# Uneven placement of row-maxima pieces and an earlier RMS scaling in phase 1; relocated ones-row fills and later head-softmax steps in phase 2

A Trainium2 kernel in raw Bass, reviewed for correctness before it was run.

## The reference

~~~python
import numpy as np
import jax
import jax.numpy as jnp
def _softmax(x, axis=-1):
    return jax.nn.softmax(x, axis=axis)
def _gelu(x):
    return jax.nn.gelu(x, approximate=True)
def _silu(x):
    return jax.nn.silu(x)
def _sigmoid(x):
    return jax.nn.sigmoid(x)
def _layernorm(x, axis=-1, eps=1e-05):
    m = jnp.mean(x, axis=axis, keepdims=True)
    v = jnp.var(x, axis=axis, keepdims=True)
    return (x - m) / jnp.sqrt(v + eps)
def _scatter_add(tgt, idx, src, axis=0):
    return tgt.at[idx].add(src)
def _segment_sum(src, seg, n):
    return jax.ops.segment_sum(src, seg, n)
kernel_name = 'mk_prb_d1_jaxref_r4_2c641e'
def setup_inputs(seed: int=0):
    np.random.seed(seed)
    _w = jnp.asarray
    def _L0_attn_setup():
        import jax, jax.numpy as jnp
        import numpy as np
        D_MODEL = 256
        N_HEADS = 16
        D_K = D_MODEL // N_HEADS
        BASE = 10000.0
        def _rope(x):
            S = x.shape[1]
            freqs = BASE ** (-(jnp.arange(0, D_K, 2, dtype=jnp.float32) / D_MODEL))
            angles = jnp.arange(S, dtype=jnp.float32)[:, None] * freqs[None, :]
            cos = jnp.cos(angles)[None, :, None, :]
            sin = jnp.sin(angles)[None, :, None, :]
            xe, xo = (x[..., 0::2], x[..., 1::2])
            x1 = xe * cos - xo * sin
            x2 = xe * sin + xo * cos
            return jnp.stack([x1, x2], axis=-1).reshape(x.shape)
        key = jax.random.key(seed)
        ks = jax.random.split(key, 7)
        B, S = (4, 1024)
        scale = 1.0 / np.sqrt(D_MODEL)
        return {'x': jax.random.normal(ks[0], (B, S, D_MODEL), jnp.float32), 'Wq': jax.random.normal(ks[1], (D_MODEL, D_MODEL), jnp.float32) * scale, 'bq': jnp.zeros((D_MODEL,), jnp.float32), 'Wk': jax.random.normal(ks[2], (D_MODEL, D_MODEL), jnp.float32) * scale, 'bk': jnp.zeros((D_MODEL,), jnp.float32), 'Wv': jax.random.normal(ks[3], (D_MODEL, D_MODEL), jnp.float32) * scale, 'bv': jnp.zeros((D_MODEL,), jnp.float32)}
    _L0_attn_in = _L0_attn_setup()
    def _L0_ffn_setup():
        import jax, jax.numpy as jnp
        import numpy as np
        EMB = 256
        HEADS = 16
        SEQ = 512
        LATENT = 128
        N_EXP = 8
        TOP_K = 2
        EXP_DIM = 512
        BATCH = 2
        EPS = 1e-06
        def _rmsnorm(x, g):
            return x * jax.lax.rsqrt(jnp.mean(x * x, axis=-1, keepdims=True) + EPS) * g
        def _mla(h, Wq, Wdkv, Wuk, Wuv, Wo):
            B, S, D = h.shape
            hd = D // HEADS
            q = (h @ Wq).reshape(B, S, HEADS, hd)
            c = h @ Wdkv
            k = (c @ Wuk).reshape(B, S, HEADS, hd)
            v = (c @ Wuv).reshape(B, S, HEADS, hd)
            scores = jnp.einsum('bqhd,bkhd->bhqk', q, k) / jnp.sqrt(jnp.asarray(hd, h.dtype))
            causal = jnp.tril(jnp.ones((S, S), bool))
            scores = jnp.where(causal, scores, jnp.asarray(-1000000000.0, h.dtype))
            a = jax.nn.softmax(scores, axis=-1)
            out = jnp.einsum('bhqk,bkhd->bqhd', a, v).reshape(B, S, D)
            return out @ Wo
        def _moe(h, gate_w, w1, w2):
            B, S, D = h.shape
            t = h.reshape(B * S, D)
            logits = t @ gate_w
            top_v, top_i = jax.lax.top_k(logits, TOP_K)
            gates = jax.nn.softmax(top_v, axis=-1)
            T = t.shape[0]
            combine = jnp.zeros((T, N_EXP), t.dtype).at[jnp.arange(T)[:, None], top_i].add(gates)
            hid = jax.nn.silu(jnp.einsum('td,edh->teh', t, w1))
            ye = jnp.einsum('teh,ehd->ted', hid, w2)
            out = jnp.einsum('te,ted->td', combine, ye)
            return out.reshape(B, S, D)
        key = jax.random.key(seed)
        ks = jax.random.split(key, 12)
        s = 0.02
        return {'x': jax.random.normal(ks[0], (BATCH, SEQ, EMB), jnp.float32), 'g1': jnp.ones((EMB,), jnp.float32), 'Wq': jax.random.normal(ks[1], (EMB, EMB), jnp.float32) * s, 'Wdkv': jax.random.normal(ks[2], (EMB, LATENT), jnp.float32) * s, 'Wuk': jax.random.normal(ks[3], (LATENT, EMB), jnp.float32) * s, 'Wuv': jax.random.normal(ks[4], (LATENT, EMB), jnp.float32) * s, 'Wo': jax.random.normal(ks[5], (EMB, EMB), jnp.float32) * s, 'g2': jnp.ones((EMB,), jnp.float32), 'gate_w': jax.random.normal(ks[6], (EMB, N_EXP), jnp.float32) * s, 'w1': jax.random.normal(ks[7], (N_EXP, EMB, EXP_DIM), jnp.float32) * s, 'w2': jax.random.normal(ks[8], (N_EXP, EXP_DIM, EMB), jnp.float32) * s}
    _L0_ffn_in = _L0_ffn_setup()
    _d = {'L0_attn_x': _L0_attn_in['x'], 'L0_attn_Wq': _L0_attn_in['Wq'], 'L0_attn_bq': _L0_attn_in['bq'], 'L0_attn_Wk': _L0_attn_in['Wk'], 'L0_attn_bk': _L0_attn_in['bk'], 'L0_attn_Wv': _L0_attn_in['Wv'], 'L0_attn_bv': _L0_attn_in['bv'], 'L0_ffn_g1': _L0_ffn_in['g1'], 'L0_ffn_Wq': _L0_ffn_in['Wq'], 'L0_ffn_Wdkv': _L0_ffn_in['Wdkv'], 'L0_ffn_Wuk': _L0_ffn_in['Wuk'], 'L0_ffn_Wuv': _L0_ffn_in['Wuv'], 'L0_ffn_Wo': _L0_ffn_in['Wo'], 'L0_ffn_g2': _L0_ffn_in['g2'], 'L0_ffn_gate_w': _L0_ffn_in['gate_w'], 'L0_ffn_w1': _L0_ffn_in['w1'], 'L0_ffn_w2': _L0_ffn_in['w2']}
    _x0 = _d['L0_attn_x']
    _d['L0_attn_x'] = jax.random.normal(jax.random.fold_in(jax.random.key(seed), 1), (4, 2048, 256), dtype=_x0.dtype)
    del _x0
    return _d
def reference(L0_attn_x, L0_attn_Wq, L0_attn_bq, L0_attn_Wk, L0_attn_bk, L0_attn_Wv, L0_attn_bv, L0_ffn_g1, L0_ffn_Wq, L0_ffn_Wdkv, L0_ffn_Wuk, L0_ffn_Wuv, L0_ffn_Wo, L0_ffn_g2, L0_ffn_gate_w, L0_ffn_w1, L0_ffn_w2):
    def _L0_attn_ref(x, Wq, bq, Wk, bk, Wv, bv):
        import jax, jax.numpy as jnp
        import numpy as np
        D_MODEL = 256
        N_HEADS = 16
        D_K = D_MODEL // N_HEADS
        BASE = 10000.0
        def _rope(x):
            S = x.shape[1]
            freqs = BASE ** (-(jnp.arange(0, D_K, 2, dtype=jnp.float32) / D_MODEL))
            angles = jnp.arange(S, dtype=jnp.float32)[:, None] * freqs[None, :]
            cos = jnp.cos(angles)[None, :, None, :]
            sin = jnp.sin(angles)[None, :, None, :]
            xe, xo = (x[..., 0::2], x[..., 1::2])
            x1 = xe * cos - xo * sin
            x2 = xe * sin + xo * cos
            return jnp.stack([x1, x2], axis=-1).reshape(x.shape)
        B, S, D = x.shape
        Q = (x @ Wq + bq).reshape(B, S, N_HEADS, D_K)
        K = (x @ Wk + bk).reshape(B, S, N_HEADS, D_K)
        V = (x @ Wv + bv).reshape(B, S, N_HEADS, D_K)
        Q = _rope(Q)
        K = _rope(K)
        score = jnp.einsum('bsid,bsjd->bsij', Q, K) / jnp.sqrt(jnp.float32(D_K))
        attn = jax.nn.softmax(score, axis=-1)
        out = jnp.einsum('bsij,bsjd->bsid', attn, V)
        return out.reshape(B, S, D)
    def _L0_ffn_ref(x, g1, Wq, Wdkv, Wuk, Wuv, Wo, g2, gate_w, w1, w2):
        import jax, jax.numpy as jnp
        import numpy as np
        EMB = 256
        HEADS = 16
        SEQ = 512
        LATENT = 128
        N_EXP = 8
        TOP_K = 2
        EXP_DIM = 512
        BATCH = 2
        EPS = 1e-06
        def _rmsnorm(x, g):
            return x * jax.lax.rsqrt(jnp.mean(x * x, axis=-1, keepdims=True) + EPS) * g
        def _mla(h, Wq, Wdkv, Wuk, Wuv, Wo):
            B, S, D = h.shape
            hd = D // HEADS
            q = (h @ Wq).reshape(B, S, HEADS, hd)
            c = h @ Wdkv
            k = (c @ Wuk).reshape(B, S, HEADS, hd)
            v = (c @ Wuv).reshape(B, S, HEADS, hd)
            scores = jnp.einsum('bqhd,bkhd->bhqk', q, k) / jnp.sqrt(jnp.asarray(hd, h.dtype))
            causal = jnp.tril(jnp.ones((S, S), bool))
            scores = jnp.where(causal, scores, jnp.asarray(-1000000000.0, h.dtype))
            a = jax.nn.softmax(scores, axis=-1)
            out = jnp.einsum('bhqk,bkhd->bqhd', a, v).reshape(B, S, D)
            return out @ Wo
        def _moe(h, gate_w, w1, w2):
            B, S, D = h.shape
            t = h.reshape(B * S, D)
            logits = t @ gate_w
            top_v, top_i = jax.lax.top_k(logits, TOP_K)
            gates = jax.nn.softmax(top_v, axis=-1)
            T = t.shape[0]
            combine = jnp.zeros((T, N_EXP), t.dtype).at[jnp.arange(T)[:, None], top_i].add(gates)
            hid = jax.nn.silu(jnp.einsum('td,edh->teh', t, w1))
            ye = jnp.einsum('teh,ehd->ted', hid, w2)
            out = jnp.einsum('te,ted->td', combine, ye)
            return out.reshape(B, S, D)
        x = x + _mla(_rmsnorm(x, g1), Wq, Wdkv, Wuk, Wuv, Wo)
        x = x + _moe(_rmsnorm(x, g2), gate_w, w1, w2)
        return x
    x = L0_attn_x
    xn = _layernorm(x, axis=-1)
    x = x + _L0_attn_ref(xn, L0_attn_Wq, L0_attn_bq, L0_attn_Wk, L0_attn_bk, L0_attn_Wv, L0_attn_bv) + _L0_ffn_ref(xn, L0_ffn_g1, L0_ffn_Wq, L0_ffn_Wdkv, L0_ffn_Wuk, L0_ffn_Wuv, L0_ffn_Wo, L0_ffn_g2, L0_ffn_gate_w, L0_ffn_w1, L0_ffn_w2)
    return x
_drawn_inputs = setup_inputs
def setup_inputs(seed=0):
    import zlib
    import numpy as np
    out = dict(_drawn_inputs(seed))
    spreads = {'L0_attn_bq': (0.0, 2.0),
     'L0_attn_bk': (0.0, 2.0),
     'L0_attn_bv': (0.0, 2.0),
     'L0_ffn_g1': (1.0, 0.6),
     'L0_ffn_g2': (1.0, 0.6)}
    factors = {'L0_ffn_Wq': 8.0,
     'L0_ffn_Wdkv': 8.0,
     'L0_ffn_Wuk': 8.0,
     'L0_ffn_Wuv': 8.0,
     'L0_ffn_Wo': 8.0,
     'L0_attn_Wq': 2.96,
     'L0_attn_Wk': 2.903,
     'L0_ffn_gate_w': 8.0,
     'L0_ffn_w1': 8.0,
     'L0_ffn_w2': 8.0}
    for name, (base, spread) in spreads.items():
        noise = np.random.default_rng([zlib.crc32(name.encode()), seed]).standard_normal(out[name].shape)
        drawn = base * np.exp(spread * noise) if base else spread * noise
        out[name] = jnp.asarray(drawn.astype(out[name].dtype))
    for name, factor in factors.items():
        out[name] = (out[name] * factor).astype(out[name].dtype)
    return out
~~~

## The kernel before

This version passed the check below.

Parts that the change does not touch are left out, as marked.

~~~python
from contextlib import ExitStack
import concourse.bass as bass
from concourse import mybir
F32 = mybir.dt.float32
BF16 = mybir.dt.bfloat16
U32 = mybir.dt.uint32
ALU = mybir.AluOpType
ACT = mybir.ActivationFunctionType
AX_X = mybir.AxisListType.X
P = 128
B, S, D = 4, 2048, 256
T = B * S
H, DH = 16, 16
L = 128
E, F = 8, 512
KD = D // P
CT = 512
TT = CT // P
NC = S // CT
HG = 4
NG = H // HG
VW = 32
EPS_LN, EPS_RMS = 1e-5, 1e-6
KT = S // P
BIG = 1e30
Q_PART = (0, 0, 1, 1, 0, 2)
K_PART = (0, 1, 0, 1, 2, 0)
SPLIT = DH * len(Q_PART)
ROWS = SPLIT + 2
HEAD_PIECES = [(i, pc, min(CT, (i + 1) * P - pc * CT)) for i in range(KT) for pc in range(i // TT + 1)]
N_LOAD = 16 * (2 * len(Q_PART) + 2)
HEAD_BLOCKS = 2 * B * NG
def wait_apart(eng, sem, value, apart):
    eng.wait_ge(sem, value)
    eng.sem_inc(apart, 1)
def load_unit(sp, qk_heads, v_units, n, q6, k6, vg, loaded):
    for g, (a, k) in enumerate(zip(Q_PART, K_PART)):
        sp.dma_start(q6[g * DH:(g + 1) * DH, :, :],
                     qk_heads[0, a, bass.ds(n * HG, HG), :, :].rearrange("h d t -> d h t")).then_inc(loaded, 16)
        sp.dma_start(k6[g * DH:(g + 1) * DH, :, :],
                     qk_heads[1, k, bass.ds(n * HG, HG), :, :].rearrange("h d t -> d h t")).then_inc(loaded, 16)
    for i in range(2):
        half = slice(i * S // 2, (i + 1) * S // 2)
        sp.dma_start(vg[:, i * KT // 2:(i + 1) * KT // 2, :],
                     v_units[bass.ds(n, 1), half, :].rearrange("a (k p) v -> p (a k) v", p=P)).then_inc(loaded, 16)
def row_piece(nc, out, q6, k6, h, piece, ident_b, mask_q):
    i, pc, width = piece
    diagonal = pc == i // TT
    last = nc.tensor.matmul(out[:, 0:width], q6[0:SPLIT, h, i * P:(i + 1) * P], k6[0:SPLIT, h, pc * CT:pc * CT + width],
                            start=True, stop=not diagonal)
    if diagonal:
        last = nc.tensor.matmul(out[:, width - P:width], ident_b[:, :], mask_q[:, :], start=False, stop=True)
    return last
def phase1_project(nc, x_v, w, xn_v, qk_parts, v_dram, head_qkv, qk_heads, v_units, q6, k6, vg):
    with ExitStack() as ctx:
        sb = lambda name, shape, dt=F32: ctx.enter_context(nc.sbuf_tensor(name, shape, dt))
        sem = lambda name: ctx.enter_context(nc.semaphore(name))
        bank = lambda name: ctx.enter_context(nc.psum_tensor(name, [P, CT], F32))
# ... lines 59 to 94 left out
        heads_ps = ctx.enter_context(nc.psum_tensor("p1_heads_ps", [P, 2 * CT], F32))
# ... lines 96 to 116 left out
        part0_done = sem("p1_part0_done")
        rest_done = sem("p1_rest_done")
        part1_done = sem("p1_part1_done")
        part2_done = sem("p1_part2_done")
        c_done = sem("p1_c_done")
        cT_done = sem("p1_cT_done")
        v_done = sem("p1_v_done")
        vx_done = sem("p1_vx_done")
        xn_stored = [sem(f"p1_xn_stored{s}") for s in range(2)]
        parts_stored = [sem(f"p1_parts_stored{s}") for s in range(2)]
        vx_stored = [sem(f"p1_vx_stored{s}") for s in range(2)]
        apart = sem("p1_apart")
        unit_loaded = sem("p1_unit_loaded")
        row_scored = sem("p1_row_scored")
        row_free = sem("p1_row_free")
        maxima_steps = sem("p1_maxima_steps")
        maxima_transposed = sem("p1_maxima_transposed")
        maxima_stored = sem("p1_maxima_stored")
        block = ctx.enter_context(nc.Block())
        QUIET = B // 2
        assert HG == 2 * (B - QUIET)
        def chunks(eng, body):
            with eng.Fori(0, QUIET) as b:
                for c in range(NC):
                    body(b, c, NC * b + c, True)
            for b in range(QUIET, B):
                for c in range(NC):
                    body(b, c, NC * b + c, b < B - 1 or c < NC - 1)
        SPOTS = 10
        def pieces_beside(b, c, spot):
            if not isinstance(b, int) or b < QUIET:
                return []
            part = len(HEAD_PIECES) // NC
            beside = [(h, piece) for h in (2 * (b - QUIET), 2 * (b - QUIET) + 1) for piece in HEAD_PIECES[c * part:(c + 1) * part]]
            first = len(beside) * (NC * (b - QUIET) + c)
            cut = slice(spot * len(beside) // SPOTS, (spot + 1) * len(beside) // SPOTS)
            return [(first + k, *beside[k]) for k in range(len(beside))[cut]]
        def uses(b, c):
            return (NC // 2) * b + c // 2
        @block.sync
        def _(sp):
            for c in range(2):
                sp.dma_start(x[:, c, :, :], x_v[0, c]).then_inc(x_loaded[c], 16)
            sp.dma_start(wq[:, :, :], w["ffn_Wq"].rearrange("(k p) n -> p k n", p=P)).then_inc(w_loaded, 16)
            sp.dma_start(wdkv[:, :, :], w["ffn_Wdkv"].rearrange("(k p) n -> p k n", p=P)).then_inc(w_loaded, 16)
            sp.dma_start(wuk[:, :], w["ffn_Wuk"]).then_inc(w_loaded, 16)
            sp.dma_start(wuv[:, :], w["ffn_Wuv"]).then_inc(w_loaded, 16)
            with nc.allow_non_contiguous_dma(reason="256 gains, once"):
                sp.dma_start(g1[:, :], w["ffn_g1"].rearrange("(k p) -> p k", p=P)).then_inc(w_loaded, 16)
            for i, name in enumerate(("q", "k", "v")):
                sp.dma_start(wh[:, :, i, :], w[f"attn_W{name}"].rearrange("(k p) n -> p k n", p=P)).then_inc(w_loaded, 16)
                sp.dma_start(bh[:, i, :], w[f"attn_b{name}"].partition_broadcast(P)).then_inc(w_loaded, 16)
# ... lines 169 to 178 left out
            load_x(0, 2)
            def body(b, c, n, follows):
                s = c % 2
                store_parts(b, c, n, 0)
                store_parts(b, c, n, 1)
                if follows:
                    store_xn(*((b, c + 1) if c + 1 < NC else (b + 1, 0)), n + 1)
                    if c + 3 < NC:
# ... lines 187 to 200 left out
            for s in range(2):
                wait_apart(sp, parts_stored[s], 16 * 4 * NC // 2, apart)
                wait_apart(sp, vx_stored[s], 16 * NG * NC // 2, apart)
            load_unit(sp, qk_heads, v_units, 0, q6, k6, vg, unit_loaded)
            with sp.Fori(1, B - 1) as b:
                for c in range(NC):
# ... lines 207 to 209 left out
            wait_apart(sp, maxima_steps, 3, apart)
            for k, part in enumerate((neg_hi, neg_lo)):
                sp.dma_start(q6[SPLIT + k:SPLIT + k + 1, :, :].rearrange("a h (i p) -> a (h i) p", p=P),
                             part[:, :]).then_inc(maxima_stored, 16)
            for s in range(2):
                wait_apart(sp, xn_stored[s], 16 * B * NC // 2, apart)
# ... lines 216 to 221 left out
        def _(pool):
# ... lines 223 to 252 left out
                wait_apart(pool, part1_done, 4 * n + j + 1, apart)
                nc.gpsimd.tensor_tensor(parts[:, s, j, 2, :], rest[:, j, :], parts[:, s, j, 1, :],
                                        ALU.subtract).then_inc(part2_done, 1)
            inverse_std(0)
            inverse_rms(0, 0)
            def body(b, c, n, follows):
                if follows:
                    inverse_std(n + 1)
                lower_parts(n, c % 2, 0)
                if follows:
                    inverse_rms(n + 1, (c + 1) % 2)
                lower_parts(n, c % 2, 1)
                lower_parts(n, c % 2, 2)
                lower_parts(n, c % 2, 3)
            chunks(pool, body)
        @block.vector
        def _(dve):
            dve.sem_inc(rest_done, 2)
            dve.sem_inc(row_free, 2)
            def moments(n, s, u):
                dve.wait_ge(x_loaded[s], 16 * (u + 1))
                for t in range(TT):
                    last = nc.vector.bn_stats(stats[:, t, :], x[:, s, t, :])
                last.then_inc(stats_done, 1)
                wait_apart(dve, stats_done, n + 1, apart)
                for t in range(TT):
                    last = nc.vector.bn_aggr(mv[:, t, :], stats[:, t, :])
                last.then_inc(mv_done, 1)
            def normalise(n, s, u):
                dve.wait_ge(rstd_done, n + 1)
                dve.wait_ge(xn_stored[s], 16 * u)
# ... lines 284 to 286 left out
                last.then_inc(xn_done, 1)
            def scale_rms(n, s):
                dve.wait_ge(rrms_done, n + 1)
                dve.wait_ge(t_done, KD * n)
# ... lines 291 to 293 left out
            def subtract_part0(n, s, j):
                dve.wait_ge(part0_done, 4 * n + j + 1)
                dve.wait_ge(part2_done, 4 * n)
                nc.vector.tensor_tensor(rest[:, j, :], qk_ps[j % 2][:, :], parts[:, s, j, 0, :],
                                        ALU.subtract).then_inc(rest_done, 1)
            def reduce_pieces(b, c, spot):
                for m, h, (i, pc, width) in pieces_beside(b, c, spot):
                    dve.wait_ge(row_scored, m + 1)
                    nc.vector.tensor_reduce(piece_max[:, h * KT + i, pc:pc + 1], row_ps[m % 2][:, 0:width], AX_X,
# ... lines 303 to 319 left out
            normalise(0, 0, 0)
            scale_rms(0, 0)
            dve.wait_ge(w_scaled, 1)
            def body(b, c, n, follows):
                s, s1 = c % 2, (c + 1) % 2
                u, u1 = uses(b, c), uses(b, c + 1)
                if follows:
                    moments(n + 1, s1, u1)
                reduce_pieces(b, c, 0)
                subtract_part0(n, s, 0)
                reduce_pieces(b, c, 1)
                take_heads(n, s, u, 0)
                reduce_pieces(b, c, 2)
                if follows:
                    normalise(n + 1, s1, u1)
                subtract_part0(n, s, 1)
                reduce_pieces(b, c, 3)
                reduce_pieces(b, c, 4)
                take_heads(n, s, u, 1)
                reduce_pieces(b, c, 5)
                take_heads(n, s, u, 2)
                reduce_pieces(b, c, 6)
                if follows:
                    scale_rms(n + 1, s1)
                subtract_part0(n, s, 2)
                reduce_pieces(b, c, 7)
                subtract_part0(n, s, 3)
                take_heads(n, s, u, 3)
                reduce_pieces(b, c, 8)
                reduce_pieces(b, c, 9)
            chunks(dve, body)
            dve.wait_ge(row_free, 2 + HG * len(HEAD_PIECES))
            nc.vector.tensor_reduce(neg_max[:, 0:HG * KT], piece_max[:, :, :], AX_X, ALU.max, negate=True
                                    ).then_inc(maxima_steps, 1)
            dve.wait_ge(maxima_transposed, 1)
            nc.vector.tensor_copy(neg_hi[:, :], t_ps[0:HG * KT, 0:P]).then_inc(maxima_steps, 1)
            dve.wait_ge(maxima_steps, 2)
            nc.vector.tensor_tensor(neg_lo[:, :], t_ps[0:HG * KT, 0:P], neg_hi[:, :], ALU.subtract).then_inc(maxima_steps, 1)
        @block.scalar
        def _(act):
# ... lines 360 to 374 left out
            for k in range(KD):
                copy_hT(0, 0, k)
            def body(b, c, n, follows):
                s = c % 2
                part0(b, c, n, s, 0)
                if follows:
                    squares(n + 1, (c + 1) % 2)
                part0(b, c, n, s, 1)
# ... lines 383 to 388 left out
                for i in range(2):
                    if follows:
                        act.wait_ge(heads_done, TT * n)
                        copy_hT(n + 1, (c + 1) % 2, i)
# ... lines 393 to 397 left out
        def _(pe):
            def transpose_h(n, k):
# ... lines 400 to 403 left out
                last.then_inc(t_done, 1)
            def score_pieces(b, c, spot):
                for m, head, piece in pieces_beside(b, c, spot):
                    if m == 0:
                        pe.wait_ge(unit_loaded, N_LOAD)
                    pe.wait_ge(row_free, m + 1)
                    row_piece(nc, row_ps[m % 2], q6, k6, head, piece, ident_b, mask_q).then_inc(row_scored, 1)
            def values(n, i):
                pe.wait_ge(vx_done, 2 * n + i)
# ... lines 413 to 439 left out
            pe.wait_ge(w_scaled, 1)
            def body(b, c, n, follows):
                s = c % 2
                pe.wait_ge(hT_done, KD * n + KD)
# ... lines 444 to 460 left out
                keys(n, 1)
                if follows:
                    transpose_h(n + 1, 0)
                values(n, 0)
                score_pieces(b, c, 7)
                head_rows(n, s, 3)
                score_pieces(b, c, 8)
                if follows:
                    transpose_h(n + 1, 1)
                score_pieces(b, c, 9)
# ... lines 471 to 475 left out
def phase2_attend(nc, qk_heads, v_units, o_dram, head_qkv, attn_rows, first_operands):
    UNITS = HEAD_BLOCKS // 2
    assert UNITS == B * NG
    STEPS = [(c, kt) for c in range(NC) for kt in range(TT * (c + 1))]
    N_STEP = len(STEPS)
    LAST = [max(i for i, (c, _) in enumerate(STEPS) if c == cc) for cc in range(NC)]
    PIECES = [(hh, *piece) for hh in range(HG) for piece in HEAD_PIECES]
    N_PIECE = len(PIECES)
    SLOTS = 3
    RING = 3
    LAG = 2
    AHEAD = 3
# ... lines 488 to 490 left out
    PIECES_BY = [sum(sum(piece_cost[:m + 1]) * sum(step_cost) <= sum(step_cost[:i + 1]) * sum(piece_cost)
                     for m in range(N_PIECE)) for i in range(N_STEP)]
    assert PIECES_BY[N_STEP - AHEAD - 1] == N_PIECE
    with ExitStack() as ctx:
        sb = lambda name, shape, dt=F32: ctx.enter_context(nc.sbuf_tensor(name, shape, dt))
        sem = lambda name: ctx.enter_context(nc.semaphore(name))
# ... lines 497 to 499 left out
        mask_k = sb("p2_mask_k", [P, P], BF16)
        q6 = [first_operands["q6"]] + [sb(f"p2_q6_{s}", [ROWS, HG, S], BF16) for s in range(1, SLOTS)]
        k6 = [first_operands["k6"]] + [sb(f"p2_k6_{s}", [ROWS, HG, S], BF16) for s in range(1, SLOTS)]
        vg = [first_operands["vg"]] + [sb(f"p2_vg_{s}", [P, KT, HG * VW]) for s in range(1, SLOTS)]
        probs = sb("p2_probs", [P, 2 * (LAG + 1), 2, CT])
        piece_max = sb("p2_piece_max", [P, HG * KT, NC])
# ... lines 506 to 520 left out
        ring_ps = [ctx.enter_context(nc.psum_tensor(f"p2_ring{i}", [P, CT], F32)) for i in range(RING)]
        st_ps = [ctx.enter_context(nc.psum_tensor(f"p2_st{i}", [P, 2, CT], F32)) for i in range(2)]
        pv_ps = ctx.enter_context(nc.psum_tensor("p2_pv", [P, CT], F32))
        consts = sem("p2_consts")
        loaded = [sem(f"p2_loaded{s}") for s in range(SLOTS)]
        ring_filled = sem("p2_ring_filled")
        ring_free = sem("p2_ring_free")
        neg_max_done = sem("p2_neg_max_done")
        neg_hi_done = sem("p2_neg_hi_done")
        neg_rows_done = sem("p2_neg_rows_done")
        neg_stored = sem("p2_neg_stored")
        st_scored = sem("p2_st_scored")
        probs_done = sem("p2_probs_done")
        pv_done = sem("p2_pv_done")
        pv_copied = sem("p2_pv_copied")
        inv_done = sem("p2_inv_done")
        o_done = sem("p2_o_done")
        head_loaded = [sem(f"p2_head_loaded{s}") for s in range(2)]
        head_steps = sem("p2_head_steps")
        head_scored = sem("p2_head_scored")
        head_max_done = sem("p2_head_max_done")
        head_shifted = sem("p2_head_shifted")
        head_probs_done = sem("p2_head_probs_done")
        head_done = sem("p2_head_done")
        head_stored = [sem(f"p2_head_stored{s}") for s in range(2)]
        o_stored = [sem(f"p2_o_stored{s}") for s in range(2)]
        apart = sem("p2_apart")
        block = ctx.enter_context(nc.Block())
        SHIFT_AT = (1, 8)
        def turn_of(s, i):
            return (N_STEP * s + i) % (LAG + 1)
        assert SLOTS * N_STEP % (LAG + 1) == 0
        unit_items = []
        for i in range(N_STEP):
            unit_items += [("piece", m) for m in range(PIECES_BY[i - 1] if i else 0, PIECES_BY[i])]
            unit_items += [("o", c) for c in range(NC - 1) if i == LAST[c] + LAG + 1]
            unit_items += [("maxima", 0)] if i == N_STEP - AHEAD + 1 else []
        unit_items.append(("o", NC - 1))
        last_items = [item for item in unit_items if item[0] == "o"]
        assert len(unit_items) % RING == 0
        def ring_item(n, has_next, what, k):
            r = (unit_items if has_next else last_items).index((what, k))
            return len(unit_items) * n + r, r % RING
        def units(eng, body):
            with eng.Fori(0, (UNITS - 1) // SLOTS) as j:
                for s in range(SLOTS):
                    body(SLOTS * j + s, s, True, j)
            body(UNITS - 1, (UNITS - 1) % SLOTS, False, (UNITS - 1) // SLOTS)
        def next_round(j, s):
            return j + (s + 1) // SLOTS
        def load(sp, n, s):
            load_unit(sp, qk_heads, v_units, n, q6[s], k6[s], vg[s], loaded[s])
        @block.sync
        def _(sp):
            def store_neg_rows(n, s):
                wait_apart(sp, neg_rows_done, n + 1, apart)
                for r, part in enumerate((neg_hi, neg_lo)):
                    sp.dma_start(q6[s][SPLIT + r:SPLIT + r + 1, :, :].rearrange("a h (i p) -> a (h i) p", p=P),
                                 part[:, :]).then_inc(neg_stored, 16)
            def store_o(n, c):
                wait_apart(sp, o_done, NC * n + c + 1, apart)
# ... lines 582 to 586 left out
            def body(n, s, loads, has_next):
                if loads:
                    wait_apart(sp, pv_done, LAG + 1 + N_STEP * n, apart)
                    load(sp, n + 2, (s + 2) % SLOTS)
                for c in range(NC - 1):
                    store_o(n, c)
                if has_next:
                    store_neg_rows(n + 1, (s + 1) % SLOTS)
                store_o(n, NC - 1)
            rounds = (UNITS - 2) // SLOTS
            with sp.Fori(0, rounds) as j:
                for s in range(SLOTS):
                    body(SLOTS * j + s, s, True, True)
            for n in range(SLOTS * rounds, UNITS):
                body(n, n % SLOTS, n + 2 < UNITS, n + 1 < UNITS)
            for s in range(2):
                wait_apart(sp, o_stored[s], 16 * UNITS * NC // 2, apart)
        @block.gpsimd
        def _(pool):
            nc.gpsimd.memset(ident[:, :], 0.0)
            nc.gpsimd.memset(ident_b[:, :], 0.0)
            nc.gpsimd.memset(mask_q[:, :], 0.0)
            nc.gpsimd.memset(mask_k[:, :], 0.0)
            nc.gpsimd.memset(neg_max[:, :], 0.0)
            nc.gpsimd.memset(piece_max[:, :, :], -3e38).then_inc(consts, 1)
            wait_apart(pool, consts, 1, apart)
            for m in (ident, ident_b):
                nc.gpsimd.affine_select(out=m[:, :], in_=m[:, :], compare_op=ALU.not_equal, fill=1.0,
                                        base=0, pattern=[[-1, P]], channel_multiplier=1)
            nc.gpsimd.affine_select(out=mask_q[:, :], in_=mask_q[:, :], compare_op=ALU.is_ge, fill=-BIG,
                                    base=0, pattern=[[-1, P]], channel_multiplier=1)
            nc.gpsimd.affine_select(out=mask_k[:, :], in_=mask_k[:, :], compare_op=ALU.is_ge, fill=-BIG,
                                    base=0, pattern=[[1, P]], channel_multiplier=-1).then_inc(consts, 1)
            for s in range(SLOTS):
                wait_apart(pool, consts, 2 + s, apart)
                nc.gpsimd.memset(k6[s][SPLIT:ROWS, :, :], 1.0).then_inc(consts, 1)
            wait_apart(pool, consts, 2 + SLOTS, apart)
            nc.gpsimd.memset(minus_one[:, :], -1.0).then_inc(head_steps, 1)
            STEPS_A, STEPS_B = 4, 10
            def steps(scored, weighed):
                return 1 + STEPS_A * scored + STEPS_B * weighed
            def load_heads(m, u):
                pool.dma_start(head_in[:, u, :, :, :].rearrange("p i h d -> p (i h d)"),
                               head_qkv[bass.ds(m, 1), :, :].rearrange("a p d -> p (a d)")).then_inc(head_loaded[u], 16)
            def step(ins, count):
                ins.then_inc(head_steps, 1)
                wait_apart(pool, head_steps, count, apart)
            def score_heads(m, u, loads, before):
                wait_apart(pool, head_loaded[u], 16 * loads, apart)
                step(nc.gpsimd.tensor_tensor(
                    terms[:, :, :, :], head_in[:, u, 0, :, :].unsqueeze(2).to_broadcast([P, H, H, DH]),
                    head_in[:, u, 1, :, :].unsqueeze(1).to_broadcast([P, H, H, DH]), ALU.mult), before + 1)
# ... lines 639 to 660 left out
                                                 src[:, :, width:2 * width], ALU.add), before + 5 + k)
                    src, width = head_sum[:, :, :], width // 2
                step(nc.gpsimd.tensor_tensor(head_inv[:, :], head_sum[:, :, 0], minus_one[:, :], ALU.pow), before + 9)
                wait_apart(pool, head_stored[u], 16 * stores, apart)
                step(nc.gpsimd.tensor_tensor(head_o[:, u, :, :], terms[:, :, :, 0], terms[:, :, :, 1], ALU.add), before + 10)
                nc.gpsimd.tensor_tensor(head_o[:, u, :, :], head_o[:, u, :, :],
                                        head_inv[:, :].unsqueeze(2).to_broadcast([P, H, DH]), ALU.mult).then_inc(head_done, 1)
                wait_apart(pool, head_done, 2 + m + 1, apart)
                pool.dma_start(attn_rows[bass.ds(m, 1), :, :].rearrange("a p d -> p (a d)"),
                               head_o[:, u, :, :].rearrange("p h d -> p (h d)")).then_inc(head_stored[u], 16)
            wait_apart(pool, head_steps, 1, apart)
            load_heads(0, 0)
            load_heads(1, 1)
            for u in range(2):
                score_heads(u, u, 1, steps(u, 0))
            with pool.Fori(0, UNITS - 1) as n:
                for u in range(2):
                    weigh_heads(2 * n + u, u, n, steps(2 * n + 2, 2 * n + u))
                    load_heads(2 * n + 2 + u, u)
                for u in range(2):
                    score_heads(2 * n + 2 + u, u, n + 2, steps(2 * n + 2 + u, 2 * n + 2))
            for u in range(2):
                weigh_heads(2 * (UNITS - 1) + u, u, UNITS - 1, steps(2 * UNITS, 2 * (UNITS - 1) + u))
            for u in range(2):
                wait_apart(pool, head_stored[u], 16 * UNITS, apart)
        @block.vector
        def _(dve):
            dve.sem_inc(ring_free, RING)
            for done in (neg_max_done, neg_hi_done, neg_rows_done):
                dve.sem_inc(done, 1)
            dve.sem_inc(head_done, 2)
# ... lines 692 to 728 left out
            def body(n, s, has_next, j):
                item = lambda what, k=0: ring_item(n, has_next, what, k)
                done = 0
                for i in range(N_STEP):
                    if i in SHIFT_AT:
                        u = SHIFT_AT.index(i)
                        shift_heads(2 * n + u, u)
                    upto = PIECES_BY[i] if has_next else 0
# ... lines 737 to 749 left out
        def _(act):
# ... lines 751 to 763 left out
            def copy_pv(n, c, has_next):
                act.wait_ge(pv_done, LAG + 1 + N_STEP * n + LAST[c] + 1)
                before = ring_item(n, has_next, "o", c - 1)[0] if c else len(unit_items) * n - 1
                act.wait_ge(ring_filled, before + 1)
                nc.scalar.copy(pv_sb[:, :], pv_ps[:, :]).then_inc(pv_copied, 1)
            def body(n, s, has_next, j):
                for i in range(N_STEP):
                    if i - 2 in SHIFT_AT:
                        u = SHIFT_AT.index(i - 2)
                        head_probs(2 * n + u, u)
                    exps(n, s, i, 0)
# ... lines 775 to 781 left out
        def _(pe):
            def row_scores(s, m, rnd, g, bank):
                hh = PIECES[m][0]
                if m == 0:
                    pe.wait_ge(loaded[s], N_LOAD * (rnd + 1))
                pe.wait_ge(ring_free, g + 1)
                row_piece(nc, ring_ps[bank], q6[s], k6[s], hh, PIECES[m][1:], ident_b, mask_q).then_inc(ring_filled, 1)
            def transpose_max(n, g, bank):
                pe.wait_ge(neg_max_done, n + 1)
                pe.wait_ge(ring_free, g + 1)
                nc.tensor.transpose(ring_ps[bank][:, 0:P], neg_max[:, :], ident[:, :]).then_inc(ring_filled, 1)
            def scores(n, s, i, u):
                c, kt = STEPS[i]
                skip = max(0, kt - TT * c) * P
                width = CT - skip
                if i == 0 and u == 0:
                    pe.wait_ge(neg_stored, 32 * (n + 1))
                    pe.wait_ge(consts, 2 + SLOTS)
                pe.wait_ge(probs_done, 2 * (N_STEP * n + i) + u + 1)
                diagonal = kt >= TT * c
                for j in range(2):
                    hh = 2 * u + j
                    last = nc.tensor.matmul(st_ps[u][:, j, 0:width], k6[s][:, hh, kt * P:(kt + 1) * P],
                                            q6[s][:, hh, c * CT + skip:(c + 1) * CT], start=True, stop=not diagonal)
                    if diagonal:
                        last = nc.tensor.matmul(st_ps[u][:, j, 0:P], ident_b[:, :], mask_k[:, :], start=False, stop=True)
                last.then_inc(st_scored, 1)
            def values(n, s, i):
                c, kt = STEPS[i]
                skip = max(0, kt - TT * c) * P
                if kt == 0:
                    pe.wait_ge(pv_copied, NC * n + c)
                pe.wait_ge(probs_done, 2 + 2 * (N_STEP * n + i) + 2)
# ... lines 815 to 826 left out
            def body(n, s, has_next, j):
                item = lambda what, k=0: ring_item(n, has_next, what, k)
                def maxima(first, end):
                    for m in range(first, end):
                        row_scores((s + 1) % SLOTS, m, next_round(j, s), *item("piece", m))
                done = 0
                for i in range(N_STEP):
                    upto = PIECES_BY[i] if has_next else 0
                    cut = [done + k * (upto - done) // 4 for k in range(5)]
                    done = upto
                    maxima(cut[0], cut[1])
                    scores(n, s, i, 0)
                    maxima(cut[1], cut[2])
                    scores(n, s, i, 1)
                    maxima(cut[2], cut[3])
                    if i >= LAG:
                        values(n, s, i - LAG)
                    maxima(cut[3], cut[4])
                    for c in range(NC - 1):
                        if i == LAST[c] + LAG + 1:
# ... lines 847 to 853 left out
ROW_TILE = 256
CAP = T + ROW_TILE
N_TILE = T * 2 // ROW_TILE + E
SORTED = E * CAP + E * ROW_TILE
def phase3_route(nc, x_v, xn_v, o_v, w, sorted_rows, res_v, pos_v, gates_v, table):
    with ExitStack() as ctx:
        sb = lambda name, shape, dt=F32: ctx.enter_context(nc.sbuf_tensor(name, shape, dt))
        sem = lambda name: ctx.enter_context(nc.semaphore(name))
        bank = lambda name: ctx.enter_context(nc.psum_tensor(name, [P, CT], F32))
# ... lines 863 to 955 left out
        ALL = B * NC
        N_LOAD = 16 * (NG + 2)
# ... lines 958 to 963 left out
        def uses(b, c):
            return (NC // 2) * b + c // 2
        @block.sync
        def _(sp):
# ... lines 968 to 983 left out
            def after(b, c):
                return (b, c) if c < NC else (b + 1, c - NC)
            wait_apart(sp, res_done, 1, apart)
            load(0, 2)
# ... lines 988 to 1047 left out
        def _(dve):
# ... lines 1049 to 1052 left out
            LINKS = 10
            def add_attention(n, s, u):
# ... lines 1055 to 1057 left out
                for i in range(2):
                    dve.wait_ge(mla_done, 2 * n + i + 1)
                    nc.vector.tensor_tensor(x2[:, 2 * i:2 * i + 2, :], mla_ps[i][:, :].rearrange("p (t d) -> p t d", d=D),
                                            xn[:, s, 2 * i:2 * i + 2, :], ALU.add).then_inc(x2_done, 1)
            def scale_rms(b, c, n):
                dve.wait_ge(rrms_done, n + 1)
                dve.wait_ge(scattered[c], 16 * 2 * TT * b)
# ... lines 1065 to 1072 left out
            def after(b, c):
                return (b, c) if c < NC else (b + 1, c - NC)
            for c in range(2):
                add_attention(c, c, 0)
                scale_rms(0, c, c)
                add_x(c, c, 0)
            def body(b, c, n, ahead):
# ... lines 1080 to 1119 left out
                nc.vector.tensor_copy(pos[:, c, :, :], pos_f[:, :, :]).then_inc(pos_done, 1)
                assert links[0] == LINKS
                if ahead >= 2:
                    scale_rms(*after(b, c + 2), n + 2)
                    add_x(n + 2, s, u2)
            chunks(dve, body)
# ... lines 1126 to 1247 left out
def phase4_experts(nc, head_qkv, w, sorted_rows, expert_rows, attn_rows, table):
    NB = T // P - HEAD_BLOCKS
    QUADS, ALL_QUADS = NB // 2, N_TILE // 4
    RT = ROW_TILE // P
    FB = F // P
    HH = H * H
    with ExitStack() as ctx:
        sb = lambda name, shape, dt=F32: ctx.enter_context(nc.sbuf_tensor(name, shape, dt))
        sem = lambda name: ctx.enter_context(nc.semaphore(name))
        bank = lambda name: ctx.enter_context(nc.psum_tensor(name, [P, CT], F32))
# ... lines 1258 to 1312 left out
        def _(sp):
# ... lines 1314 to 1321 left out
            wait_apart(sp, w_loaded, 16, apart)
            def body(g, has_blocks, first, last):
                for i in range(4):
                    n, u = 4 * g + i, i % 2
# ... lines 1326 to 1333 left out
                    sp.dma_start(w2[:, u, :, :], w["ffn_w2"][bass.ds(e, 1), :, :].rearrange("a (k p) f -> p (a k) f", p=P)
                                 ).then_inc(w1_loaded[u], 16)
                    if has_blocks and i % 2 and not first:
                        load_block(2 * g + i // 2, i // 2)
            quads(sp, body)
# ... lines 1339 to 1413 left out
        def _(act):
# ... lines 1415 to 1430 left out
            copy_rows(0)
            def body(g, has_blocks, first, last):
                for i in range(4):
                    n, u = 4 * g + i, i % 2
# ... lines 1435 to 1441 left out
                    m = 2 * g + i // 2
                    if i % 2 == 0 and not (first and i == 0) and has_blocks:
                        probabilities(m - 1, 1 - i // 2)
                        if not first:
                            copy_q(m, i // 2, g + 1)
                    if not has_blocks and first and i == 0:
                        probabilities(NB - 1, 1)
                    act.wait_ge(y_done, 2 + n + 1)
# ... lines 1450 to 1458 left out
        def _(pe):
# ... lines 1460 to 1487 left out
            transpose_rows(0, 0, 0)
            def body(g, has_blocks, first, last):
                for i in range(4):
                    n, u = 4 * g + i, i % 2
# ... lines 1492 to 1496 left out
def phase5_combine(nc, res_v, attn_v, pos_v, gates_v, expert_rows, out_v):
    with ExitStack() as ctx:
        sb = lambda name, shape, dt=F32: ctx.enter_context(nc.sbuf_tensor(name, shape, dt))
        sem = lambda name: ctx.enter_context(nc.semaphore(name))
# ... lines 1501 to 1566 left out
INPUTS = ["attn_x", "attn_Wq", "attn_bq", "attn_Wk", "attn_bk", "attn_Wv", "attn_bv", "ffn_g1", "ffn_Wq", "ffn_Wdkv",
          "ffn_Wuk", "ffn_Wuv", "ffn_Wo", "ffn_g2", "ffn_gate_w", "ffn_w1", "ffn_w2"]
def build(nc, w, out):
    dram = lambda name, shape, dt=F32: nc.dram_tensor(name, shape, dt, kind="Internal").ap()
# ... lines 1571 to 1587 left out
    with ExitStack() as ctx:
        first = {name: ctx.enter_context(nc.sbuf_tensor(f"first_{name}", shape, dt))
                 for name, shape, dt in (("q6", [ROWS, HG, S], BF16), ("k6", [ROWS, HG, S], BF16), ("vg", [P, KT, HG * VW], F32))}
        phase1_project(nc, by_chunk(x), w, by_chunk(xn), qk, v.rearrange("(b g) t v -> b g t v", b=B), by_chunk(heads),
                       qk_heads, v, **first)
# ... lines 1593 to 1599 left out
def kernel(**inputs):
# ... lines 1601 to 1605 left out
    for name in INPUTS:
        a = np.ascontiguousarray(inputs[f"L0_{name}"])
        arrays[name] = a
        w[name] = nc.dram_tensor(name, list(a.shape), mybir.dt.from_np(a.dtype), kind="ExternalInput").ap()
    out = nc.dram_tensor("out", [T, D], F32, kind="ExternalOutput").ap()
# ... lines 1611 to 1614 left out
~~~

## The change

The change rebalances work among the engines at the end of phase 1 and the start of phase 2. Phase 1 spreads the 20 row-maxima pieces of a chunk over its ten spots by an explicit table and scales the next chunk's rows one step earlier. The constant-one rows of the key operands no longer all precede phase 2's work: slot 0 is filled at the end of phase 1, and slots 1 and 2 are filled between GpSimd's first head scores under their own semaphore. The per-token head softmax moves to later steps of each unit, so that VectorE and ScalarE do not wait for GpSimd's scores.

~~~diff
--- before.py
+++ after.py
@@ -128,8 +128,9 @@
         apart = sem("p1_apart")
         unit_loaded = sem("p1_unit_loaded")
         row_scored = sem("p1_row_scored")
         row_free = sem("p1_row_free")
+        ones_set = sem("p1_ones_set")
         maxima_steps = sem("p1_maxima_steps")
         maxima_transposed = sem("p1_maxima_transposed")
         maxima_stored = sem("p1_maxima_stored")
         block = ctx.enter_context(nc.Block())
@@ -141,17 +142,17 @@
                     body(b, c, NC * b + c, True)
             for b in range(QUIET, B):
                 for c in range(NC):
                     body(b, c, NC * b + c, b < B - 1 or c < NC - 1)
-        SPOTS = 10
+        AT_SPOT = (2, 2, 2, 3, 1, 3, 2, 3, 0, 2)
         def pieces_beside(b, c, spot):
             if not isinstance(b, int) or b < QUIET:
                 return []
             part = len(HEAD_PIECES) // NC
+            assert sum(AT_SPOT) == 2 * part
             beside = [(h, piece) for h in (2 * (b - QUIET), 2 * (b - QUIET) + 1) for piece in HEAD_PIECES[c * part:(c + 1) * part]]
             first = len(beside) * (NC * (b - QUIET) + c)
-            cut = slice(spot * len(beside) // SPOTS, (spot + 1) * len(beside) // SPOTS)
-            return [(first + k, *beside[k]) for k in range(len(beside))[cut]]
+            return [(first + k, *beside[k]) for k in range(sum(AT_SPOT[:spot]), sum(AT_SPOT[:spot + 1]))]
         def uses(b, c):
             return (NC // 2) * b + c // 2
         @block.sync
         def _(sp):
@@ -264,8 +265,10 @@
                 lower_parts(n, c % 2, 1)
                 lower_parts(n, c % 2, 2)
                 lower_parts(n, c % 2, 3)
             chunks(pool, body)
+            nc.gpsimd.memset(k6[SPLIT:ROWS, :, :], 1.0).then_inc(ones_set, 1)
+            wait_apart(pool, ones_set, 1, apart)
         @block.vector
         def _(dve):
             dve.sem_inc(rest_done, 2)
             dve.sem_inc(row_free, 2)
@@ -336,12 +339,12 @@
                 reduce_pieces(b, c, 3)
                 reduce_pieces(b, c, 4)
                 take_heads(n, s, u, 1)
                 reduce_pieces(b, c, 5)
+                if follows:
+                    scale_rms(n + 1, s1)
                 take_heads(n, s, u, 2)
                 reduce_pieces(b, c, 6)
-                if follows:
-                    scale_rms(n + 1, s1)
                 subtract_part0(n, s, 2)
                 reduce_pieces(b, c, 7)
                 subtract_part0(n, s, 3)
                 take_heads(n, s, u, 3)
@@ -534,8 +537,9 @@
         pv_done = sem("p2_pv_done")
         pv_copied = sem("p2_pv_copied")
         inv_done = sem("p2_inv_done")
         o_done = sem("p2_o_done")
+        ones_set = sem("p2_ones_set")
         head_loaded = [sem(f"p2_head_loaded{s}") for s in range(2)]
         head_steps = sem("p2_head_steps")
         head_scored = sem("p2_head_scored")
         head_max_done = sem("p2_head_max_done")
@@ -545,9 +549,9 @@
         head_stored = [sem(f"p2_head_stored{s}") for s in range(2)]
         o_stored = [sem(f"p2_o_stored{s}") for s in range(2)]
         apart = sem("p2_apart")
         block = ctx.enter_context(nc.Block())
-        SHIFT_AT = (1, 8)
+        SHIFT_AT = (12, 20)
         def turn_of(s, i):
             return (N_STEP * s + i) % (LAG + 1)
         assert SLOTS * N_STEP % (LAG + 1) == 0
         unit_items = []
@@ -616,12 +620,9 @@
             nc.gpsimd.affine_select(out=mask_q[:, :], in_=mask_q[:, :], compare_op=ALU.is_ge, fill=-BIG,
                                     base=0, pattern=[[-1, P]], channel_multiplier=1)
             nc.gpsimd.affine_select(out=mask_k[:, :], in_=mask_k[:, :], compare_op=ALU.is_ge, fill=-BIG,
                                     base=0, pattern=[[1, P]], channel_multiplier=-1).then_inc(consts, 1)
-            for s in range(SLOTS):
-                wait_apart(pool, consts, 2 + s, apart)
-                nc.gpsimd.memset(k6[s][SPLIT:ROWS, :, :], 1.0).then_inc(consts, 1)
-            wait_apart(pool, consts, 2 + SLOTS, apart)
+            wait_apart(pool, consts, 2, apart)
             nc.gpsimd.memset(minus_one[:, :], -1.0).then_inc(head_steps, 1)
             STEPS_A, STEPS_B = 4, 10
             def steps(scored, weighed):
                 return 1 + STEPS_A * scored + STEPS_B * weighed
@@ -672,8 +673,10 @@
             load_heads(0, 0)
             load_heads(1, 1)
             for u in range(2):
                 score_heads(u, u, 1, steps(u, 0))
+                nc.gpsimd.memset(k6[1 + u][SPLIT:ROWS, :, :], 1.0).then_inc(ones_set, 1)
+                wait_apart(pool, ones_set, 1 + u, apart)
             with pool.Fori(0, UNITS - 1) as n:
                 for u in range(2):
                     weigh_heads(2 * n + u, u, n, steps(2 * n + 2, 2 * n + u))
                     load_heads(2 * n + 2 + u, u)
@@ -795,9 +798,10 @@
                 skip = max(0, kt - TT * c) * P
                 width = CT - skip
                 if i == 0 and u == 0:
                     pe.wait_ge(neg_stored, 32 * (n + 1))
-                    pe.wait_ge(consts, 2 + SLOTS)
+                    if s:
+                        pe.wait_ge(ones_set, s)
                 pe.wait_ge(probs_done, 2 * (N_STEP * n + i) + u + 1)
                 diagonal = kt >= TT * c
                 for j in range(2):
                     hh = 2 * u + j
~~~

## The check

The check is the build for the chip, then a run in the instruction-level simulator with its race detector on. The run must end, and the outputs must be finite and agree with the reference within bounds. The ways it can end:

A. it passes
B. a data race: two accesses to the same memory (SBUF, PSUM or DRAM) that nothing orders, a PSUM bank conflict among them
C. a semaphore race: a wait that different increments can meet, or an increment or clear that is not ordered with a wait and can change what the wait sees
D. deadlock or hang: instructions wait on each other for ever, whether the build finds the cycle, the simulator stops, or the run times out
E. NaN or inf turns up in an output or on the way
F. wrong values: finite, but they differ from the reference by more than the check allows
G. a read of memory that was never written or still holds another tile's data, or an access out of bounds
H. the build refuses the kernel: no space, an operand or instruction that the hardware rules do not allow, or a check of the builder such as low-precision accumulation
I. the chip stops the program with an error

## The review, before the run

**Ones rows, slot 0.** GpSimd writes `k6[SPLIT:ROWS, :, :]` (partitions 96 and 97) after `chunks(pool, body)`. `wait_apart(pool, ones_set, 1, apart)` then holds it until the memset has landed. PE reads all 98 rows only in phase 2's `scores`, after the phase 1 block ends. The maxima rows of `q6` for unit 0 rely on that same boundary. Concurrent users touch only partitions 0 to 95: `load_unit` writes `g * DH:(g + 1) * DH` with g up to 5, and `row_piece` reads `0:SPLIT`. Later loads leave the ones intact.

**Ones rows, slots 1 and 2.** The memset of `k6[1 + u]` raises `ones_set` to 1, then 2, with a GpSimd wait between. PE waits `ones_set >= s` before the first full-row read of units 1 and 2. Later rounds find the value at 2. Increments come from one engine in order, so no wait is ambiguous. The two initial `score_heads` calls need only their loads, so PE cannot block them. `head_steps` counts are untouched because the memsets use another semaphore.

**`consts`.** It now ends at 2 instead of 5. GpSimd's own wait was lowered to 2, and PE's `2 + SLOTS` wait is gone. PE still needs `ident_b`, `mask_q` and `mask_k`, which GpSimd writes in phase 2. No other PE wait on `consts` is shown.

The old order argues that one exists. About 160 pieces over 37 steps is roughly 4.3 per step, and step 0 is full width. `PIECES_BY[0]` should therefore be at least 4 and `cut[1]` at least 1. Piece 0 is diagonal and reads `ident_b` and `mask_q`, and `maxima(cut[0], cut[1])` runs before the old wait inside `scores`. The earlier version would have raced unless PE had already waited for 2 in the omitted setup.

**`AT_SPOT`.** HEAD_PIECES has 4·(1+2+3+4) = 40 entries, so `part` is 10 and 20 pieces fall in each chunk. The table sums to 20. Both engines use the same slice, so indices m are contiguous and match.

With two row banks, PE's piece m needs m−1 reductions. Spots 3, 5 and 7 now hold three pieces, so PE cannot leave such a spot until VectorE has entered it and reduced one. VectorE must not need later PE work to get there.
- Spot 7: VectorE first needs `take_heads` 2 and `subtract_part0` 2. PE has already issued `keys(n, 1)`; `head_rows` 3 and the second transpose follow.
- Spot 5 needs `head_rows` 1 earlier on PE, and spot 3 needs the second query half earlier. Those PE lines are omitted. The visible tail aligns with VectorE: `head_rows` 3 lies between spots 7 and 8, as does `take_heads` 3.

**Earlier `scale_rms`.** It waits `rrms_done >= n + 2`. That follows the squares and GpSimd's `lower_parts(n, c % 2, 0)`, which follow `normalise` and `subtract_part0` 0, both already behind it. It also waits `t_done >= KD * (n + 1)`, satisfied by the previous body. `take_heads` 2 is merely delayed: PE's `head_rows` 2 needs only `take_heads` 1.

**`SHIFT_AT = (12, 20)`.** VectorE shifts at steps 12 and 20; ScalarE exponentiates at 14 and 22, below 40 steps. VectorE's work before the shift at 12 needs ScalarE only through steps before 14, and its work before the shift at 20 only through steps before 22. GpSimd's next scores need only those probabilities. Per-head counts depend on m, not on the step.

**Rest.** No shape, PSUM allocation or arithmetic changes. Each phase gains one semaphore.

Least trust: PE's omitted setup for `consts` in phase 2, then PE's omitted spot order in phase 1.

A 0.84, B 0.05, C 0.01, D 0.06, E 0.01, F 0.01, G 0.01, H 0.01, I 0.00

Forecast: A

## The result

The version failed with a data race.

~~~text
RaceCondition: Serialization hazard (Pool instruction with Q7 core 6 writing SBUF partitions 96-111 then Pool instruction with Q7 core 0 writing SBUF partitions 96-111): the earlier instruction is Pool instruction #225 and engine Pool is only synchronized with Pool instructions through #224 when the current instruction issues; two Q7 cores both reading, or both writing, the same 16 SBUF partitions at the same time can corrupt data and hang the Pool engine (seen on trn2 hardware). Make the Pool engine wait for the earlier instruction's completion before it issues the current one.
Earlier instruction:
I-1192 :  PL TensorTensor out=[dt.bfloat16@p1_parts_set+11776:[[12288, 128], [1, 512]]] in=[dt.float32@p1_rest_set+1536:[[2048, 128], [1, 512]], dt.bfloat16@p1_parts_set+11264:[[12288, 128], [1, 512]]] op=AluOpType.subtract  update:S[p1_part2_done]++1
Current instruction:
I-1193 :  PL Memset out=[dt.bfloat16@first_k6_set+786432:[[8192, 2], [1, 8192]]] mode=Const constant=16256  update:S[p1_ones_set]++1
~~~

## The repair

A later version passed the same check. Against the failing version:

~~~diff
--- before.py
+++ after.py
@@ -260,18 +260,19 @@
                 if follows:
                     inverse_std(n + 1)
                 lower_parts(n, c % 2, 0)
                 if follows:
                     inverse_rms(n + 1, (c + 1) % 2)
                 lower_parts(n, c % 2, 1)
                 lower_parts(n, c % 2, 2)
                 lower_parts(n, c % 2, 3)
             chunks(pool, body)
+            wait_apart(pool, part2_done, 4 * B * NC, apart)
             nc.gpsimd.memset(k6[SPLIT:ROWS, :, :], 1.0).then_inc(ones_set, 1)
             wait_apart(pool, ones_set, 1, apart)
         @block.vector
         def _(dve):
             dve.sem_inc(rest_done, 2)
             dve.sem_inc(row_free, 2)
             def moments(n, s, u):
                 dve.wait_ge(x_loaded[s], 16 * (u + 1))
                 for t in range(TT):
~~~

## Why

The fault is the placement of one new fill in phase 1's GpSimd program. It comes directly after the last chunk's work, with a wait behind it and none in front:

`chunks(pool, body)`
`nc.gpsimd.memset(k6[SPLIT:ROWS, :, :], 1.0).then_inc(ones_set, 1)`

**The earlier instruction.** The last call in `body` is `lower_parts(n, c % 2, 3)`. It ends in the subtract that writes `parts[:, s, j, 2, :]` and updates `part2_done`.

The printed output offset is 11776 in a row of 12288 elements. With two buffers of four groups of three 512-wide parts, 1·6144 + 3·1536 + 2·512 = 11776. That is s = 1, j = 3, part 2. I-1192 stands just before I-1193, so it is the last subtract of the last chunk, n = 15.

**The current instruction.** I-1193 starts at element 786432 = 96·8192 and spans 2 rows of 8192, which is `k6[SPLIT:ROWS]` with `SPLIT` = 96. Its constant 16256 is 0x3F80, bf16 1.0.

**What is missing.** Nothing makes GpSimd wait for the subtract. Its last wait before the memset is `wait_apart(pool, part1_done, 4 * n + j + 1, apart)`, which precedes the subtract. This fits the message that Pool is synchronised only through #224 while the subtract is #225.

The two instructions write different tensors, so no byte is shared. The detector objects to the cores. It assigns the subtract's partitions 96-111 to Q7 core 6 and the two-row memset at partition 96 to Q7 core 0. Two cores may therefore write the same 16 partitions at once. That a two-row fill at 96 runs on core 0 rests on the message.

**How the change brought it in.** The version before filled all three slots in phase 2 with `wait_apart(pool, consts, 2 + s, apart)` in front of each memset, so each fill waited for the Pool work before it. Moving slot 0's fill to phase 1 kept the wait behind the memset and dropped the one in front.

**The repair.** One line is added before the memset: `wait_apart(pool, part2_done, 4 * B * NC, apart)`. `part2_done` rises once per subtract. With B = 4 and NC = 4 there are 16 chunks of four subtracts, 64 in all, and the wait asks for 4·4·4 = 64. It is met only when the last subtract has completed on all its cores. That orders the two instructions, so it cures the hazard and does not merely silence the check.

**What has nothing to do with it.** The repair is the only difference from the failing version, and the repaired version passes. The uneven `AT_SPOT` table, the earlier `scale_rms`, `SHIFT_AT = (12, 20)`, the removed PE wait on `consts` and the fills of `k6[1 + u]` in phase 2 all stay as they were. The phase 2 fills follow `score_heads`; its end is left out of the listing, but the passing run shows they are ordered well enough for this check. The wait behind the failing memset orders later work only and could not help.

The evidence does not show what the simulated values would have been without the detector.

## On a chip

It could do harm: the tool's message says that two Q7 cores writing the same 16 partitions at once can corrupt data and hang the Pool engine, as seen on trn2 hardware. The Trainium skill's page "GPSIMD Engine Reference" supports the missing order, since a core may start the next Pool instruction while others still write the last one's output, but its measured harm is a stale read, not this write against write. The page also gives partitions 96-111 to core 6, so the clash with core 0 rests on the message alone. This kernel was not run on a chip.

## The review in hindsight

The review missed the fault, with B at 0.05. The gap lies in the paragraph on slot 0, which says "`wait_apart(pool, ones_set, 1, apart)` then holds it until the memset has landed", and then "Concurrent users touch only partitions 0 to 95". Both statements hold for `k6`, but they cover too little. The review looked at what comes after the memset and at other users of `k6`. It did not ask whether the Pool instruction in front, which writes another tensor, needs to be ordered with it.

The code showed the missing wait, though not that the memset runs on core 0, which comes from the tool's message. The deleted loop had `wait_apart(pool, consts, 2 + s, apart)` before each memset, and the review read those waits only as counts of `consts`. Reading backwards from the new memset, the nearest Pool instruction is the subtract ending in `.then_inc(part2_done, 1)`, and no GpSimd wait on `part2_done` follows it. A full 128-partition write followed by a two-row write at partition 96 is the pair to ask about, because Pool program order is no barrier between Q7 cores.

Its least trusted places, PE's setup for `consts` and the order of the spots, stayed unchanged in the version that passed. The counts for `AT_SPOT`, `ones_set` in phase 2 and the steps of `SHIFT_AT` held.

## What to carry to other kernels

When a GpSimd instruction is moved, look at the Pool instructions before it whose completion GpSimd has not waited for, the one directly before it first, even if they touch different tensors. If one of a pair covers all partitions and the other only a few rows starting at a high partition, different Q7 cores may write the same 16 partitions, and Pool program order does not keep them apart. Put a wait on the earlier instruction's own completion count in front of the later one; a wait behind it does not order this pair. When waits are deleted along with the code they surrounded, list what each of them ordered.
